# A change to a kernel

A Trainium2 kernel in raw Bass. Each change is traced through the code before it is run; then its result is given, and at the end why.

## The inputs

From the reference program:

~~~python
kernel_name = 'mk_seq_preln_d1_jaxref_r8_7ce3b1'
~~~

The reference program's inputs, by name, type and shape:

~~~text
L0_attn_x: float32 [4, 1024, 128]
L0_attn_Wqkv: float32 [128, 384]
L0_attn_Wout: float32 [128, 128]
L0_ffn_group_centroids: float32 [8, 128]
L0_ffn_expert_centroids: float32 [32, 128]
L0_ffn_bias: float32 [32]
L0_ffn_wg: float32 [32, 128, 256]
L0_ffn_wu: float32 [32, 128, 256]
L0_ffn_wd: float32 [32, 256, 128]
L0_ffn_sg: float32 [128, 256]
L0_ffn_su: float32 [128, 256]
L0_ffn_sd: float32 [256, 128]
~~~

## The kernel

This version passes the check below. Parts that the changes do not touch are left out, as marked.

~~~python
from collections import namedtuple
from contextlib import ExitStack
import concourse.bass as bass
from concourse import mybir
F32 = mybir.dt.float32
F32R = mybir.dt.float32r
BF16 = mybir.dt.bfloat16
U32 = mybir.dt.uint32
ALU = mybir.AluOpType
ACT = mybir.ActivationFunctionType
AX = mybir.AxisListType
P = 128
H, DH, WIN = 16, 8, 64
HALF = DH // 2
STRIP = 64
NS = P // STRIP
NG = H // NS
Q_PARTS = (0, 1, 2, 0, 1, 0)
K_PARTS = (0, 0, 0, 1, 1, 2)
PEN_ROW = len(Q_PARTS) * DH
PW = 2 * P
NX = 4
NU = PW // P * H // 4
NEG = -1e30
NE, NGR, TOPG, TOPK = 32, 8, 4, 4
# ... lines 26 to 31 left out
def constants(N, T):
# ... lines 33 to 35 left out
    theta = (1.0 / np.float32(10000.0) ** (np.arange(HALF, dtype=np.float32) / np.float32(HALF))).astype(np.float32)
    freq = (np.arange(T).astype(np.float32)[None, :] * theta[p % HALF][:, None]).astype(np.float32)
    sign = np.where(p % DH < HALF, -1.0, 1.0)[:, None]
    kb = np.arange(P)[None, :]
    head_rows = np.zeros((P, NG), np.float32)
    for s in range(NS):
        for part in range(2):
            head_rows[STRIP * s + part * NG:STRIP * s + (part + 1) * NG] = np.eye(NG)
    fields = {
        "ident": np.eye(P),
        "before": (p[:, None] < p[None, :]),
# ... lines 47 to 53 stand in the diff
        "limit": np.tile((np.arange(NE) + 1) * cap, (P, 1)),
        "pair": ((p[:, None, None] * (N // P) + np.arange(N // P)[None, :, None]) * TOPK + np.arange(TOPK)).reshape(P, -1),
        "cos": np.cos(freq),
        "sin": np.sin(freq) * sign,
    }
    at, where = 0, {}
# ... lines 60 to 62 left out
    return np.concatenate([np.asarray(a, np.float32) for a in fields.values()], 1), where, cap
def block_kernel(nc, x, w_qkv, w_out, group_c, expert_c, bias, w_g, w_u, w_d, s_g, s_u, s_d, const, out, where, cap):
    BT, T, D = x.shape
    N = BT * T
    NT = N // P
    NP = N // PW
    NSLOT = NE * cap
    ST = cap // P
    ROW = D + 2
    OOB = float(1 << 20)
    QK_SCALE = float(DH) ** -0.5
    CH = cap // 2
    TAB = where["cos"][0]
    SHARED_EARLY = 2
    NR = 16
# ... lines 78 to 84 stand in the diff
    slots_d = nc.dram_tensor("expert_slots", [NSLOT, ROW], F32, kind="Internal").ap()
    pairs_d = nc.dram_tensor("pair_results", [N * TOPK, D], F32, kind="Internal").ap()
    qk_d = nc.dram_tensor("rotated_parts", [D, 6, N], BF16, kind="Internal").ap()
    slots_v = slots_d.rearrange("(e p j) c -> e p (j c)", p=P, j=ST)
    pairs_v = pairs_d.rearrange("(p t k) d -> t p (k d)", p=P, k=TOPK)
    with ExitStack() as ctx:
        def sb(name, shape, dt=F32, stack=None):
            return (stack or ctx).enter_context(nc.sbuf_tensor(name, shape, dt))
        def sem(name):
            return ctx.enter_context(nc.semaphore(name))
        bank = [ctx.enter_context(nc.psum_tensor(f"bank{i}", [P, 512], F32)) for i in range(8)]
# ... lines 96 to 99 left out
        def field(name):
            at, n = where[name]
            return cst[:, at:at + n]
        ident = field("ident")
        numbers = field("numbers")
        pair = field("pair")
        wqkv = sb("wqkv", [P, 3 * D])
        wsw = sb("wsw", [P, 2 * D])
# ... lines 108 to 114 stand in the diff
        mT = sb("mT", [P, PW], BF16)
        cent = sb("cent", [NGR + NE, D])
        cent_sq = sb("cent_sq", [NGR + NE, D])
# ... lines 118 to 134 left out
        r1 = sb("r1", [P, 2, PW])
        parts = sb("parts", [P, 3, 2, PW], BF16)
# ... lines 137 to 139 left out
        pvT = sb("pvT", [P, 2, 512])
# ... lines 141 to 145 left out
        es = sb("es", [P, 2, NE])
# ... lines 147 to 159 left out
        marks = sb("marks", [P, 2, 3, NE], BF16)
# ... lines 161 to 170 left out
        fill = sb("fill", [P, ST, ROW])
        zero = sb("zero", [P, TOPK * D])
# ... lines 173 to 175 left out
        with ExitStack() as attention_only:
            qS = sb("qS", [P, NX, NG, PW], BF16, attention_only)
            kS = sb("kS", [P, NX, NG, WIN + PW], BF16, attention_only)
            pt = sb("pt", [P, NU, 512], F32, attention_only)
            vals = sb("vals", [P, 2, 2, 2, H, 32], F32, attention_only)
# ... lines 181 to 184 left out
        yout = sb("yout", [P, 2, ST, D])
        rload = sb("rload", [P, NR, TOPK, D])
        results = [rload[:, 2 * c:2 * c + 2] for c in range(NR // 2)]
# ... lines 188 to 194 stand in the diff
        xgT_done xgT_hi xgT_lo wgu_hi wgu_lo gu_done h_act h_mul down_done y_evac ypair_ready yidx_ready half_sum comb_step stored""".split()
        S = namedtuple("Semaphores", names)(*[sem(n) for n in names])
        strips = [sem(f"strips{b}") for b in range(NX)]
# ... lines 198 to 203 left out
        def wait(eng, s, value):
            if not (isinstance(value, int) and value < 1):
                eng.wait_ge(s, value)
        def hold(eng):
            eng.nop(nofuse=True)
# ... lines 209 to 230 left out
        def _(sp):
            sp.dma_start(x_all[:, 0:4, :], x_v[:, 0:4, :]).then_inc(S.x_first, 16)
            sp.dma_start(cst[:, :], const[:, 0:TAB]).then_inc(S.const_loaded, 16)
            sp.dma_start(tabs[:, :, :], const[:, TAB:TAB + 2 * T].rearrange("p (w t) -> p w t", w=2))\
              .then_inc(S.tab_loaded, 16)
            sp.wait_ge(S.wqkv_loaded, 16)
            sp.dma_start(x_all[:, 4:NT, :], x_v[:, 4:NT, :]).then_inc(S.x_loaded, 16)
            def load_wgu(e, c):
                sp.dma_start(wgu[:, c, 0], w_g[e]).then_inc(wgu_arrived[c], 16)
                sp.dma_start(wgu[:, c, 1], w_u[e]).then_inc(wgu_arrived[c], 16)
            def load_wdn(e, c):
# ... lines 242 to 258 stand in the diff
                lead = WIN if m % NX else 0
                sp.wait_ge(S.split_hi, m + 1)
                sp.wait_ge(S.split_mid, m + 1)
                sp.wait_ge(S.split_lo, m + 1)
                sp.dma_start(qk_d[:, :, cols], parts[:, :, :, :].rearrange("p a w t -> p (a w) t"))\
                  .then_inc(S.qk_written, 16)
                wait(sp, S.p2_scores, NU * (m - NX + 1))
                sp.wait_ge(S.qk_written, 16 * (m + 1))
                for s in range(NS):
                    for r in range(len(Q_PARTS)):
                        rows = slice(STRIP * s + DH * r, STRIP * s + DH * (r + 1))
                        sp.dma_start(qS[rows, m % NX, :, :], by_strip[s, 2 * Q_PARTS[r], :, :, cols])\
                          .then_inc(strips[m % NX], 16)
# ... lines 272 to 280 stand in the diff
                if m == NX:
                    sp.dma_start(sgw[:, :], s_g).then_inc(S.w_loaded, 16)
                    sp.dma_start(suw[:, :], s_u).then_inc(S.w_loaded, 16)
                    sp.dma_start(sdw[:, :, :], s_d.rearrange("(c p) n -> p c n", c=2)).then_inc(S.w_loaded, 16)
# ... lines 285 to 287 left out
            for b in range(NB):
                sp.wait_ge(dispatched[b], 16 * 2 * TOPK * len(range(b, NP, NB)))
            for e in range(2):
                load_slots(e, e)
            def reload(e, c):
                sp.wait_ge(S.xgT_done, 2 * (e - 1))
                sp.wait_ge(S.ypair_ready, e - 1)
                load_slots(e, c)
                sp.wait_ge(S.wgu_lo, e - 1)
                load_wgu(e, c)
            def reload_down(e, c):
                sp.wait_ge(S.down_done, e - 1)
# ... lines 300 to 308 left out
            for b in range(2):
                sp.wait_ge(y_sent[b], 16 * ST * (NE // 2))
            sp.wait_ge(S.zeroed, 16 * NZERO)
            pairs_in = pairs_d.rearrange("(p t k) d -> p t (k d)", p=P, k=TOPK)
            def load_results(q):
                c = q % (NR // 2)
                sp.dma_start(results[c].rearrange("p t k d -> p (t k d)"),
# ... lines 316 to 318 left out
            for q in range(NR // 2, NT // 2):
                sp.wait_ge(S.comb_step, CSTEPS * (q - NR // 2 + 1))
                load_results(q)
        @block.gpsimd
# ... lines 323 to 328 stand in the diff
            g.memset(zero[:, :], 0.0).then_inc(S.zero_done, 1)
            g.memset(xT_all[:, 0:WIN], 0.0).then_inc(S.fills, 1)
            g.memset(mp[:, :, :, :], 0.0).then_inc(S.fills, 1)
            def step(n, f, p, s, w, r, z):
                y = z - 1 if z is not None else NP - 1 if n is None and f is None and r is None else None
                if z == 0:
                    y = None
                def dispatch(m, j, k):
                    g.indirect_dma_start(
                        out=slots_d, out_offset=bass.IndirectOffsetOnAxis(ap=sidx[:, m % NB, j, k:k + 1], axis=0),
                        in_=xfe[:, m % NB, j, k, :], in_offset=None, bounds_check=NSLOT - 1,
                        oob_is_err=False).then_inc(dispatched[m % NB], 16)
                def paced(maxima_done):
# ... lines 342 to 349 stand in the diff
                        pool.wait_ge(S.cent_len, 1)
                    g.tensor_tensor(pn[:, n % 2], ve1[:, :], mhalf[:, 0:2], ALU.pow).then_inc(S.n_pow, 1)
                if n == 0:
                    pool.wait_ge(S.cent_sum, 1)
                    g.tensor_scalar(cent_n[:, 1:2], cent_n[:, 0:1], 1e-24, None, ALU.max).then_inc(S.cent_len, 1)
# ... lines 355 to 365 stand in the diff
                    if f is not None:
                        pool.wait_ge(S.rope_sum, f + 1)
                        hold(pool)
                    dispatch(y, 1, 3)
                if z is not None:
                    if z == 0:
                        pool.wait_ge(S.filled, 16 * NFILL)
                    pool.wait_ge(S.xf_copied, 3 * z + 3)
                    pool.wait_ge(S.xf_ready, 2 * z + 2)
                    pool.wait_ge(S.gate_done, 2 * z + 2)
                    pool.wait_ge(S.slot_ready, z + 1)
# ... lines 377 to 394 stand in the diff
                for c in range(2):
                    e = 2 * i + c
                    pool.wait_ge(S.yidx_ready, e + 1)
                    for j in range(ST):
                        pool.wait_ge(S.y_evac, ST * e + (j + 1))
                        hold(pool)
# ... lines 401 to 405 left out
        def _(act):
# ... lines 407 to 410 left out
            act.dma_start(wout[:, :], w_out).then_inc(S.attn_w_loaded, 16)
            act.dma_start(bias_b[:, :], bias.rearrange("(o e) -> o e", o=1).broadcast_to([P, NE]))\
               .then_inc(S.attn_w_loaded, 16)
# ... lines 414 to 422 stand in the diff
                        wait(act, S.pv_done, 2 * (s - 1) + (j + 1))
                        for st in range(NS):
                            u = 4 * j + NS * c + st
                            act.wait_ge(S.p2_scores, NU * s + (u + 1))
                            a.activation(pt[:, u], bank[2 + st][:, :], ACT.Exp, scale=QK_SCALE).then_inc(S.exp_done, 1)
                def values_out(j):
                    if s is not None:
                        act.wait_ge(S.pv_done, 2 * s + (j + 1))
                        wait(act, S.pvT_done, 2 * s - 1 + j)
                        a.copy(pvT[:, j], bank[6][:, :]).then_inc(S.pv_evac, 1)
# ... lines 433 to 438 stand in the diff
                    wait(act, S.gate_done, 2 * z)
                    for j in range(2):
                        a.activation(ex4[:, j], ed4[:, j], ACT.Exp, accum_out=exs[:, j:j + 1]).then_inc(S.gate_exp, 1)
                exponentials(0, 1)
                if w is not None:
                    act.wait_ge(S.oT_done, w + 1)
                    a.copy(oT[:, :], bank[7][:, 0:PW]).then_inc(S.oT_evac, 1)
                if f is not None:
# ... lines 447 to 452 stand in the diff
                        a.copy(xfe[:, r % NB, j, 1:TOPK, 0:D],
                               xfe[:, r % NB, j, 0:1, 0:D].broadcast_to([P, TOPK - 1, D])).then_inc(S.xf_copied, 1)
                    a.copy(xfe[:, r % NB, :, :, D:D + 1],
# ... lines 456 to 458 left out
                if r is not None:
                    act.wait_ge(S.xfT_done, r + 1)
                    a.copy(xfT_all[:, r * PW:(r + 1) * PW], bank[5][:, 0:PW]).then_inc(S.xfT_evac, 1)
                exponentials(1, 0)
# ... lines 463 to 469 stand in the diff
                    a.copy(vals[:, b, :, 1, :, 0:DH], new).then_inc(S.v_evac, 1)
                    a.copy(vals[WIN:P, b, :, 0, :, 0:DH], new[0:WIN]).then_inc(S.v_evac, 1)
                    a.copy(vals[0:WIN, b, 1, 0, :, 0:DH], new[WIN:P, 0]).then_inc(S.v_evac, 1)
                    if p:
                        act.wait_ge(S.v_evac, 3 * p)
                        a.copy(vals[0:WIN, b, 0, 0, :, 0:DH], vals[WIN:P, 1 - b, 1, 1, :, 0:DH]).then_inc(S.v_prev, 1)
# ... lines 476 to 481 stand in the diff
                    act.wait_ge(S.mT_done, p + 1)
                    wait(act, S.p2_scores, NU * p)
                    a.copy(mT[:, :], bank[7][:, :].bitcast(BF16)[:, 0:PW]).then_inc(S.mT_evac, 1)
# ... lines 485 to 492 left out
            def expert_step(en, e, ed):
# ... lines 494 to 498 left out
                if en is not None:
                    act.wait_ge(wgu_arrived[en.b], 32 * (en.half + 1))
                    wait(act, S.gu_done, 8 * (en.n - 1))
                    a.copy(wgu_parts[:, en.b, 0], wgu[:, en.b]).then_inc(S.wgu_hi, 1)
# ... lines 503 to 505 left out
                if ed is not None:
                    act.wait_ge(S.down_done, ed.n + 1)
                    wait(act, y_sent[ed.b], 16 * ST * ed.half)
# ... lines 509 to 522 left out
        def _(pe):
            mm = nc.tensor.matmul
            pe.wait_ge(S.const_loaded, 16)
            pe.wait_ge(S.wqkv_loaded, 16)
# ... lines 527 to 532 stand in the diff
                    for st in range(NS):
                        rows = slice(STRIP * st, STRIP * (st + 1))
                        for hb in range(2):
                            mm(bank[st][hb * WIN:(hb + 1) * WIN, :].rearrange("p (c j) -> p c j", c=4),
                               ident_b[rows, rows], maskq_b[rows, :].unsqueeze(1).broadcast_to([STRIP, 4, P]),
                               start=True, stop=False, skip_group_check=True)
                    for i in range(4):
                        for st in range(NS):
                            rows = slice(STRIP * st, STRIP * (st + 1))
                            for hb in range(2):
                                at = j * P + hb * WIN
                                last = mm(bank[st][hb * WIN:(hb + 1) * WIN, i * P:(i + 1) * P],
                                          qS[rows, p % NX, 4 * c + i, at:at + WIN],
                                          kS[rows, p % NX, 4 * c + i, at:at + P],
                                          start=False, stop=(i == 3), skip_group_check=True)
                            if i == 3:
# ... lines 549 to 554 stand in the diff
                    for st in range(NS):
                        rows = slice(STRIP * st, STRIP * (st + 1))
                        mm(bank[2 + st][:, :].rearrange("p (c j) -> p c j", c=4), maskq_b[rows, :],
                           eye2_b[rows, :].unsqueeze(1).broadcast_to([STRIP, 4, P]),
                           start=True, stop=False, skip_group_check=True)
                    for i in range(4):
                        for st in range(NS):
                            rows = slice(STRIP * st, STRIP * (st + 1))
                            mm(bank[2 + st][:, i * P:(i + 1) * P], pick[rows, 4 * c + i, :], mT[rows, j * P:(j + 1) * P],
                               start=False, stop=False, skip_group_check=True)
                    for i in range(4):
                        for hb in range(2):
                            for st in range(NS):
                                rows = slice(STRIP * st, STRIP * (st + 1))
                                at = j * P + hb * WIN
                                last = mm(bank[2 + st][:, i * P + hb * WIN:i * P + (hb + 1) * WIN],
                                          kS[rows, s % NX, 4 * c + i, at:at + P],
                                          qS[rows, s % NX, 4 * c + i, at:at + WIN], start=False,
                                          stop=(i == 3 and hb == 1), skip_group_check=True)
                                if i == 3 and hb == 1:
                                    last.then_inc(S.p2_scores, 1)
                def weighted_values(j, c):
                    pe.wait_ge(S.exp_done, NU * s + 4 * j + NS * (c + 1))
                    if c == 0:
                        wait(pe, S.pv_evac, 2 * s + j)
                        wait(pe, S.onorm, 2 * s)
                    for i in range(0, 4, 2):
                        for hb in range(2):
                            for ii in (i, i + 1):
                                for st in range(NS):
                                    h = NS * (4 * c + ii) + st
                                    at = ii * P + hb * WIN
                                    to = h // 4 * P + hb * WIN
                                    last = mm(bank[6][32 * (h % 4):32 * (h % 4 + 1), to:to + WIN],
                                              vals[:, s % 2, j, hb, h, :], pt[:, 4 * j + NS * c + st, at:at + WIN],
# ... lines 590 to 607 stand in the diff
                    wait(pe, S.rope_s, f)
# ... lines 609 to 630 stand in the diff
                    if z is not None:
                        pe.wait_ge(S.pos_read, z + 1)
                    if s is not None:
                        pe.wait_ge(S.v_evac, 3 * s + 3)
                    wait(pe, S.rope_c, f)
                    cols = xT_all[:, WIN + f * PW:WIN + (f + 1) * PW]
                    for c in range(2):
                        last = mm(bank[4][:, c * PW:(c + 1) * PW], wqkv[:, c * D:(c + 1) * D], cols, start=True, stop=True)
                    last.then_inc(S.proj_done, 1)
                    for c in range(2):
                        last = mm(bank[5][:, c * PW:(c + 1) * PW], wsw[:, c * D:(c + 1) * D], cols, start=True, stop=True)
                    last.then_inc(S.proj_done, 1)
                    if f == 0:
# ... lines 644 to 657 stand in the diff
                    pe.wait_ge(S.onorm, 2 * w + 2)
                    for j in range(2):
                        last = nc.tensor.transpose(bank[7][:, j * P:(j + 1) * P], on[:, j], ident)
                    last.then_inc(S.oT_done, 1)
                if s is not None:
                    pe.wait_ge(S.v_evac, 3 * s + 3)
                    wait(pe, S.v_prev, s)
                    weighted_values(0, 0)
                    weighted_values(0, 1)
                if p is not None:
                    first_scores(1, 0)
                if w is not None:
                    pe.wait_ge(S.oT_evac, w + 1)
                    for j in range(2):
                        last = mm(bank[7][:, PW + j * D:PW + (j + 1) * D], oT[:, j * P:(j + 1) * P], wout[:, :],
                                  start=True, stop=True)
                    last.then_inc(S.wout_done, 1)
                if r is not None:
# ... lines 676 to 680 left out
                    for j in range(2):
                        last = nc.tensor.transpose(bank[5][:, j * P:(j + 1) * P], xfe[:, r % NB, j, 0, 0:D], ident)
                    last.then_inc(S.xfT_done, 1)
                if s is not None:
                    second_scores(1, 0)
                if p is not None:
                    if f is not None:
                        pe.wait_ge(S.rope_c, f + 1)
                    if z is not None:
                        pe.wait_ge(S.pos_read, z + 1)
                    wait(pe, S.v_evac, 3 * p)
                    for j in range(2):
                        at = WIN + p * PW + j * P
                        last = mm(bank[4][:, j * D:(j + 1) * D], xT_all[:, at:at + P], wqkv[:, 2 * D:3 * D],
                                  start=True, stop=True)
                    last.then_inc(S.v_done, 1)
                if p is not None:
                    first_scores(1, 1)
                if r is not None:
                    pe.wait_ge(S.xfT_evac, r + 1)
                    for j in range(2):
                        at = PW + j * (NGR + NE)
                        last = mm(bank[5][:, at:at + NGR + NE], xfT_all[:, r * PW + j * P:r * PW + (j + 1) * P],
                                  centT[:, :], start=True, stop=True)
                    last.then_inc(S.router_done, 1)
# ... lines 706 to 709 left out
                if p is not None:
# ... lines 711 to 713 left out
                    for j in range(2):
                        last = nc.tensor.transpose(bank[7][:, :].bitcast(BF16)[:, j * P:(j + 1) * P],
# ... lines 716 to 725 left out
            def shared_step(m, md):
# ... lines 727 to 735 left out
                if md is not None:
                    pe.wait_ge(S.sh_mul, 2 * md.n + 2)
                    wait(pe, S.sh_added, md.n - 1)
                    for j in range(4):
                        for h in range(2):
                            last = mm(bank[4 + md.b][:, j * D:(j + 1) * D], sact[:, md.b, h, j * P:(j + 1) * P],
                                      sdw[:, h, :], start=(h == 0), stop=(h == 1))
                    last.then_inc(S.sh_down, 1)
            shared_steps(shared_step, 0, SHARED_EARLY)
            pe.wait_ge(S.sh_added, SHARED_EARLY)
            def expert_step(en, e, ed):
                def gate_up(ch):
                    for h in range(2):
                        for w in range(2):
                            wait(pe, (S.h_act, S.h_mul)[w],
                                 4 * e.n + (2 * ch + h - 1) if not isinstance(e.n, int) or e.n else 2 * ch + h - 1)
                            for wp, xp in ((0, 0), (0, 1), (1, 0)):
                                last = mm(bank[2 + 2 * w + h][:, 0:CH],
# ... lines 754 to 756 left out
                            last.then_inc(S.gu_done, 1)
# ... lines 758 to 770 left out
                if ed is not None:
                    pe.wait_ge(wdn_arrived[ed.b], 16 * (ed.half + 1))
                    pe.wait_ge(S.h_mul, 4 * ed.n + 4)
                    wait(pe, S.y_evac, ST * ed.n)
                    for j in range(ST):
                        for h in range(2):
                            last = mm(bank[6 + j // 4][:, j % 4 * D:(j % 4 + 1) * D],
                                      hact[:, ed.b, h, j * P:(j + 1) * P], wdn[:, ed.b, h, :],
                                      start=(h == 0), stop=(h == 1))
                    last.then_inc(S.down_done, 1)
# ... lines 781 to 783 left out
            pe.wait_ge(S.h_act, 4 * NE)
            pe.wait_ge(S.h_mul, 4 * NE)
            shared_steps(shared_step, SHARED_EARLY, N // 512)
# ... lines 787 to 793 stand in the diff
                row = lambda t: x_all[:, t, :]
                by_group = lambda ap: ap.rearrange("p j (g e) -> p j g e", g=NGR)
                by_head = lambda bk: bk[:, :].rearrange("p (h d) -> p h d", h=H)
                def first_stats():
# ... lines 798 to 801 left out
                    for j in range(2):
                        dve.wait_ge(S.ln1, 6 * n + 1 + j)
                        hold(dve)
# ... lines 805 to 809 left out
                def first_norm():
                    dve.wait_ge(S.n_pow, n + 1)
                    wait(dve, S.xnT_done, n)
                    for j in range(2):
                        v.tensor_scalar(xn[:, j], row(2 * n + j), mv1[:, n % 2, j, 0:1], pn[:, n % 2, j:j + 1],
                                        ALU.subtract, ALU.mult).then_inc(S.xn_ready, 1)
                def maxima(j, c):
                    for st in range(NS):
                        u = 4 * j + NS * c + st
                        dve.wait_ge(S.p1_scores, NU * p + (u + 1))
                        v.tensor_reduce(mx[:, j, st, 4 * c:4 * c + 4], bank[st][:, :].rearrange("p (c j) -> p c j", c=4),
                                        AX.X, ALU.max).then_inc(S.p1_reduced, 1)
                top = mx[:, :, :, :].rearrange("p j s g -> p (j s) g")
                minus_part = lambda part: mp[:, :, :, part * NG:(part + 1) * NG].rearrange("p j s g -> p (j s) g")
                def minus():
# ... lines 825 to 831 stand in the diff
                                           ALU.subtract).then_inc(S.negm, 1)
                def rotate():
                    at = f % NX * PW
                    if f == 0:
                        dve.wait_ge(S.tab_loaded, 16)
                    for q, (t, bk, done) in enumerate(((ta, bank[4], S.rope_c), (tb, bank[5], S.rope_s))):
                        dve.wait_ge(S.proj_done, 2 * f + 1 + q)
                        v.tensor_tensor(t[:, :, :], bk[:, :].rearrange("p (c t) -> p c t", c=2),
                                        tabs[:, q:q + 1, at:at + PW].broadcast_to([P, 2, PW]), ALU.mult).then_inc(done, 1)
# ... lines 841 to 844 left out
                def rest():
                    dve.wait_ge(S.split_hi, f + 1)
                    wait(dve, S.split_mid, f)
                    v.tensor_tensor(r1[:, :, :], rr[:, :, :], parts[:, 0], ALU.subtract).then_inc(S.split_rest, 1)
                def low():
                    dve.wait_ge(S.split_mid, f + 1)
                    v.tensor_tensor(parts[:, 2], r1[:, :, :], parts[:, 1], ALU.subtract).then_inc(S.split_lo, 1)
                def normalise():
                    for j in range(2):
                        dve.wait_ge(S.pvT_done, 2 * w + j + 1)
                        v.reciprocal(rec[:, j], by_head(bank[7 - j])[:, :, DH]).then_inc(S.recip, 1)
                    wait(dve, S.oT_done, w)
                    for j in range(2):
                        dve.wait_ge(S.recip, 2 * w + j + 1)
                        v.tensor_tensor(on[:, j].rearrange("p (h d) -> p h d", h=H), by_head(bank[7 - j])[:, :, 0:DH],
                                        rec[:, j].unsqueeze(2).broadcast_to([P, H, DH]), ALU.mult).then_inc(S.onorm, 1)
                def add_attention():
                    dve.wait_ge(S.wout_done, w + 1)
                    xs = x_all[:, 2 * w:2 * w + 2, :]
                    v.tensor_tensor(xs, xs, bank[7][:, PW:2 * PW].rearrange("p (j d) -> p j d", j=2), ALU.add)\
                     .then_inc(S.x1_ready, 1)
                def second_stats():
                    dve.wait_ge(S.x1_ready, w + 1)
                    for j in range(2):
                        hold(dve)
                        v.bn_stats(st2[:, j], row(2 * w + j)).then_inc(S.ln2, 1)
                    for j in range(2):
                        dve.wait_ge(S.ln2, 8 * w + 1 + j)
                        hold(dve)
                        v.bn_aggr(mv2[:, w % 2, j], st2[:, j]).then_inc(S.ln2, 1)
                def lengths():
                    var = mv2[:, w % 2, :, 1]
                    dve.wait_ge(S.ln2, 8 * w + 4)
                    wait(dve, S.w_pow, w)
                    v.tensor_scalar(pin[:, 0], var, EPS, None, ALU.add).then_inc(S.ln2, 1)
                    dve.wait_ge(S.ln2, 8 * w + 5)
                    v.reciprocal(ve[:, 0], pin[:, 0]).then_inc(S.ln2, 1)
# ... lines 882 to 885 left out
                def second_norm():
# ... lines 887 to 927 left out
                def experts():
                    dve.wait_ge(S.route, 16 * r + 10)
                    for j in range(2):
                        hold(dve)
                        v.max(em8[:, j], es[:, j]).then_inc(S.route, 1)
                    for j in range(2):
                        dve.wait_ge(S.route, 16 * r + 11 + j)
                        hold(dve)
                        v.max_index(ei8[:, j], em8[:, j], es[:, j]).then_inc(S.route, 1)
# ... lines 937 to 939 left out
                def mark():
# ... lines 941 to 945 left out
                    wait(dve, S.pos_done, r - 1)
                    with nc.allow_low_precision("marks are 0 or 1"):
                        v.tensor_reduce(marks[:, r % 2, 1:3], oh[:, :, :, :].rearrange("p j k e -> p j e k"), AX.X, ALU.add)\
                         .then_inc(S.sel_ready, 1)
                def totals():
                    dve.wait_ge(S.sel_ready, r + 1)
                    wait(dve, S.acc_ready, r)
                    wait(dve, S.pos_done, r)
                    with nc.allow_low_precision("whole numbers under 256"):
                        v.tensor_reduce(marks[:, 1 - r % 2, 0], marks[:, r % 2].rearrange("p a e -> p e a"), AX.X, ALU.add)\
                         .then_inc(S.acc_ready, 1)
                def places():
                    dve.wait_ge(S.pos_done, z + 1)
                    both = bank[4][:, 0:2 * NE].rearrange("p (j e) -> p j e", j=2)
# ... lines 960 to 962 left out
                    v.scalar_tensor_tensor(place[:, :, :], over[:, :, :], OOB, both, ALU.mult, ALU.add)\
                     .then_inc(S.pos_read, 1)
                def chosen():
                    dve.wait_ge(S.pos_read, z + 1)
                    v.tensor_tensor(ohp[:, :, :, :], oh[:, :, :, :],
                                    place[:, :, :].unsqueeze(2).broadcast_to([P, 2, TOPK, NE]), ALU.mult).then_inc(S.slots, 1)
# ... lines 969 to 974 left out
                def gates():
# ... lines 976 to 978 left out
                    v.tensor_tensor(xfe[:, z % NB, :, :, D + 1], ex4[:, :, :],
                                    exr[:, :].unsqueeze(2).broadcast_to([P, 2, TOPK]), ALU.mult).then_inc(S.gate_done, 1)
                def at(m, operation, *args):
# ... lines 982 to 1010 stand in the diff
                    into = wsw[:, :].rearrange("p (m c i) -> p m c i", c=2, i=HALF)
                    given = wqkv[:, 0:2 * D].rearrange("p (m c i) -> p m c i", c=2, i=HALF)
# ... lines 1013 to 1015 left out
                    dve.wait_ge(S.strip_zero, 1)
                    v.tensor_copy(kS[:, 0, :, 0:WIN], field("pen").unsqueeze(2).broadcast_to([P, NG, WIN]))\
                     .then_inc(S.strip_pen, 1)
                if f == 0:
                    for copy in (v.tensor_copy(ident_b[:, :], ident),
                                 v.tensor_copy(before_b[:, :], field("before")),
# ... lines 1022 to 1024 left out
                        copy.then_inc(S.casts, 1)
# ... lines 1026 to 1028 left out
                    v.tensor_copy(centT[:, :], bank[0][:, 0:NGR + NE]).then_inc(S.centT_evac, 1)
# ... lines 1030 to 1122 left out
~~~

## The check

Each version is built for the chip and then run in the instruction-level simulator with its race detector on. The run must end, and the outputs must be finite and agree with the reference within bounds. A version can fail by a data race, a semaphore race, a deadlock, NaN or inf, wrong values, a read of memory that it has not written, or a refusal by the build. The simulator fills memory that was never written with NaN and refuses most reads of bytes that still belong to an earlier tile. The race detector takes semaphore waits and drains, with what follows from them, as order. Queue order serves between TensorE's matmuls and transposes, except in the row-tile case below; on another engine it does not order a compute instruction's write after an earlier compute instruction's read, whatever the distance. It also counts as data races, when nothing orders them, two engines on one PSUM bank and 32-partition quadrant, reads included; two matmuls from different row tiles of one tiling mode into one bank and quadrant; and two Pool instructions in which different Q7 cores both read or both write the same 16 partitions, the cores being counted from each operand's start partition. A wait on an engine's compute instruction covers its earlier compute instructions. Most reads of SBUF or PSUM bytes last written under another tensor's name are refused, padding included.

## Change 1, to the kernel above

~~~diff
--- before.py
+++ after.py
@@ -47,7 +47,7 @@
         "maskq": np.where((kb > p[:, None] % WIN) & (kb <= p[:, None] % WIN + WIN), 0.0, NEG),
         "eye2": (kb % WIN == p[:, None] % WIN),
         "head_rows": head_rows,
-        "one": (p % STRIP == PEN_ROW)[:, None],
+        "zero": np.zeros((P, 1)),
         "pen": np.where(p % STRIP == PEN_ROW, NEG, 0.0)[:, None],
         "numbers": np.tile(np.arange(NE), (P, 1)),
         "first": np.tile(np.arange(NE) * (cap // P), (P, 1)),
@@ -78,7 +78,7 @@
     CSTEPS = 2
     NB = 3
     NZERO = NT
-    NFILL = NE
+    NFILL = 8
     assert D == P and cap % P == 0 and NT % 2 == 0 and H * DH == D and T % PW == 0 and T // PW == NX
     x_v = x.rearrange("b (t p) d -> p (b t) d", p=P)
     out_v = out.rearrange("b (t p) d -> p (b t) d", p=P)
@@ -108,7 +108,8 @@
         wout = sb("wout", [P, D])
         ident_b = sb("ident_b", [P, P], BF16)
         before_b = sb("before_b", [P, P], BF16)
-        ones_b = sb("ones_b", [P, P], BF16)
+        ones_wide = sb("ones_wide", [P, PW], BF16)
+        ones_b = ones_wide[:, 0:P]
         maskq_b = sb("maskq_b", [P, P], BF16)
         eye2_b = sb("eye2_b", [P, P], BF16)
         pick = sb("pick", [P, NG, P], BF16)
@@ -188,7 +189,7 @@
         names = """const_loaded tab_loaded x_first x_loaded wqkv_loaded attn_w_loaded w_loaded cent_loaded fill_done zero_done
         filled zeroed cent_sum cent_len cent_unit centT_done centT_evac casts pick_cast fills swapped strip_ones strip_zero
         strip_pen ln1 n_pow xn_ready xnT_done xnT_evac proj_done rope_c rope_s rope_sum split_hi split_rest split_mid split_lo
-        qk_written v_done v_evac v_prev p1_scores p1_reduced negm mT_done mT_evac
+        qk_written v_done v_evac v_prev vals_zero p1_scores p1_reduced negm mT_done mT_evac
         p2_scores exp_done pv_done pv_evac pvT_done recip onorm oT_done oT_evac wout_done x1_ready ln2 w_pow xf_ready xf_copied
         xfT_done xfT_evac router_done sc_ready route gate_exp gate_done sel_ready acc_ready pos_done
         pos_read slots slot_ready sh_gu sh_act sh_mul sh_down sh_added
@@ -242,17 +243,16 @@
                 sp.dma_start(wdn[:, c], w_d[e].rearrange("(h p) n -> p h n", p=P)).then_inc(wdn_arrived[c], 16)
             def load_slots(e, c):
                 sp.dma_start(xg[:, c].rearrange("p j c -> p (j c)"), slots_v[e]).then_inc(xg_arrived[c], 16)
-            def fill_slots(es):
-                for e in es:
-                    sp.dma_start(slots_v[e], fill[:, :, :].rearrange("p j c -> p (j c)")).then_inc(S.filled, 16)
             def zero_pairs(ts):
                 for t in ts:
                     sp.dma_start(pairs_v[t], zero[:, :]).then_inc(S.zeroed, 16)
             by_strip = qk_d.rearrange("(g s d) a t -> s a d g t", s=NS, d=DH)
-            sp.wait_ge(S.fill_done, 3)
-            fill_slots(range(8))
-            sp.wait_ge(S.strip_ones, 1)
-            sp.wait_ge(S.strip_zero, 1)
+            sp.wait_ge(S.strip_zero, 2)
+            sp.wait_ge(S.casts, 1)
+            for s in range(NS):
+                at = STRIP * s + PEN_ROW
+                sp.dma_start(qS[at:at + 1].rearrange("p x g t -> p (x g) t"),
+                             ones_wide[at:at + 1, :].unsqueeze(1).broadcast_to([1, NX * NG, PW])).then_inc(S.strip_ones, 16)
             sp.wait_ge(S.strip_pen, 1)
             for m in range(NP):
                 cols = slice(m * PW, (m + 1) * PW)
@@ -272,9 +272,7 @@
                         sp.dma_start(kS[rows, m % NX, :, WIN - lead:WIN + PW],
                                      by_strip[s, 2 * K_PARTS[r] + 1, :, :, m * PW - lead:(m + 1) * PW])\
                           .then_inc(strips[m % NX], 16)
-                if m < 3:
-                    fill_slots(range(8 + 8 * m, 16 + 8 * m))
-                elif m < 11:
+                if 3 <= m < 11:
                     if m == 3:
                         sp.wait_ge(S.zero_done, 1)
                     zero_pairs(range(4 * (m - 3), 4 * (m - 2)))
@@ -323,6 +321,7 @@
         def _(pool):
             g = nc.gpsimd
             g.memset(mhalf[:, :], -0.5).then_inc(S.cent_len, 1)
+            g.memset(qS[:, :, :, :].rearrange("p x g t -> p (x g t)").bitcast(F32), 0.0).then_inc(S.strip_zero, 1)
             g.memset(fill[:, :, 0:D], 0.0).then_inc(S.fill_done, 1)
             g.memset(fill[:, :, D:D + 1], OOB).then_inc(S.fill_done, 1)
             g.memset(fill[:, :, D + 1:ROW], 0.0).then_inc(S.fill_done, 1)
@@ -342,8 +341,6 @@
                     if p is not None:
                         pool.wait_ge(S.p1_reduced, NU * p + maxima_done)
                         hold(pool)
-                if y is not None:
-                    dispatch(y, 1, 0)
                 if n is not None:
                     pool.wait_ge(S.ln1, 6 * n + 6)
                     if n == 0:
@@ -355,11 +352,14 @@
                     pool.wait_ge(S.cent_len, 2)
                     g.tensor_tensor(cent_n[:, 2:3], cent_n[:, 1:2], mhalf[0:NGR + NE, 0:1], ALU.pow)\
                      .then_inc(S.cent_len, 1)
-                    g.memset(vals[:, :, :, :, :, :], 0.0).then_inc(S.fills, 1)
-                    pool.wait_ge(S.fills, 3)
+                    pool.wait_ge(S.vals_zero, 1)
                     g.memset(vals[:, :, :, :, :, DH:DH + 1], 1.0).then_inc(S.fills, 1)
                 if y is not None:
                     paced(2)
+                    dispatch(y, 1, 0)
+                    if z is not None:
+                        pool.wait_ge(S.pos_read, z + 1)
+                        hold(pool)
                     dispatch(y, 1, 1)
                     paced(4)
                     dispatch(y, 1, 2)
@@ -377,18 +377,20 @@
                     hold(pool)
                     paced(6)
                     dispatch(z, 0, 0)
+                    if w is not None:
+                        pool.wait_ge(S.ln2, 8 * w + 4)
+                        hold(pool)
+                    dispatch(z, 0, 1)
+                    if n is not None:
+                        pool.wait_ge(S.xn_ready, 2 * n + 2)
+                        hold(pool)
+                    dispatch(z, 0, 2)
+                    paced(8)
+                    dispatch(z, 0, 3)
                 if w is not None:
                     pool.wait_ge(S.ln2, 8 * w + 8)
                     g.tensor_tensor(pout[:, w % 2], pin[:, :, :], mhalf[:, :].rearrange("p (a j) -> p a j", a=2), ALU.pow)\
                      .then_inc(S.w_pow, 1)
-                if z is not None:
-                    dispatch(z, 0, 1)
-                    paced(8)
-                    dispatch(z, 0, 2)
-                    if f is not None:
-                        pool.wait_ge(S.split_lo, f + 1)
-                        hold(pool)
-                    dispatch(z, 0, 3)
             attention_steps(step)
             pool.wait_ge(S.zeroed, 16 * NZERO)
             with pool.Fori(0, NE // 2) as i:
@@ -414,9 +416,14 @@
             act.wait_ge(S.cent_loaded, 32)
             a.activation(cent_sq[:, :], cent[:, :], ACT.Square, accum_out=cent_n[:, 0:1]).then_inc(S.cent_sum, 1)
             act.wait_ge(S.const_loaded, 16)
-            a.copy(qS[:, :, :, :].rearrange("p x g t -> p (x g t)"),
-                   field("one").broadcast_to([P, NX * NG * PW])).then_inc(S.strip_ones, 1)
-            a.copy(pick[:, :, :], field("head_rows").unsqueeze(2).broadcast_to([P, NG, P])).then_inc(S.pick_cast, 1)
+            a.copy(vals[:, :, :, :, :, :].rearrange("p x j b h c -> p (x j b h c)"),
+                   field("zero").broadcast_to([P, 2 * 2 * 2 * H * 32])).then_inc(S.vals_zero, 1)
+            def fill_slots(i):
+                per = NE // NFILL
+                act.dma_start(slots_v[i * per:(i + 1) * per].rearrange("e p c -> p e c"),
+                              fill[:, :, :].rearrange("p j c -> p (j c)").unsqueeze(1)
+                              .broadcast_to([P, per, ST * ROW])).then_inc(S.filled, 16)
+            act.wait_ge(S.fill_done, 3)
             def step(n, f, p, s, w, r, z):
                 def exponentials(j, c):
                     if s is not None:
@@ -433,6 +440,8 @@
                 if f is not None:
                     act.wait_ge(S.xnT_done, f + 1)
                     a.copy(xT_all[:, WIN + f * PW:WIN + (f + 1) * PW], bank[5][:, 0:PW]).then_inc(S.xnT_evac, 1)
+                if f is not None and f < 3:
+                    fill_slots(3 * f)
                 exponentials(0, 0)
                 if z is not None:
                     act.wait_ge(S.route, 16 * z + 15)
@@ -447,6 +456,8 @@
                     act.wait_ge(S.rope_sum, f + 1)
                     wait(act, S.qk_written, 16 * f)
                     a.copy(parts[:, 0], rr[:, :, :]).then_inc(S.split_hi, 1)
+                if f is not None and f < 3:
+                    fill_slots(3 * f + 1)
                 if r is not None:
                     act.wait_ge(S.xf_ready, 2 * r + 2)
                     for j in range(2):
@@ -463,7 +474,8 @@
                 if p is not None:
                     act.wait_ge(S.v_done, p + 1)
                     if p == 0:
-                        act.wait_ge(S.fills, 4)
+                        act.wait_ge(S.vals_zero, 1)
+                        act.wait_ge(S.fills, 3)
                     wait(act, S.pv_done, 2 * (p - 1))
                     new = bank[4][:, 0:PW].rearrange("p (j h d) -> p j h d", j=2, h=H)
                     b = p % 2
@@ -476,6 +488,10 @@
                 if f is not None:
                     act.wait_ge(S.split_rest, f + 1)
                     a.copy(parts[:, 1], r1[:, :, :]).then_inc(S.split_mid, 1)
+                if f == 1:
+                    a.copy(pick[:, :, :], field("head_rows").unsqueeze(2).broadcast_to([P, NG, P])).then_inc(S.pick_cast, 1)
+                if f is not None and f < 2:
+                    fill_slots(3 * f + 2)
                 exponentials(1, 1)
                 values_out(1)
                 if p is not None:
@@ -527,6 +543,12 @@
             def step(n, f, p, s, w, r, z):
                 def first_scores(j, c):
                     u = NU * p + 4 * j + NS * c
+                    if u == 0:
+                        pe.wait_ge(S.casts, 6)
+                        pe.wait_ge(S.centT_evac, 1)
+                        pe.wait_ge(S.strip_ones, 16 * NS)
+                        pe.wait_ge(S.strip_zero, 2)
+                        pe.wait_ge(S.strip_pen, 1)
                     if u == NU * p:
                         pe.wait_ge(strips[p % NX], 16 * 2 * NS * len(Q_PARTS) * (p // NX + 1))
                     wait(pe, S.p1_reduced, u)
@@ -549,6 +571,10 @@
                                 last.then_inc(S.p1_scores, 1)
                 def second_scores(j, c):
                     u = NU * s + 4 * j + NS * c
+                    if u == 0:
+                        pe.wait_ge(S.pick_cast, 1)
+                        pe.wait_ge(S.fills, 3)
+                        pe.wait_ge(S.attn_w_loaded, 16 * 2)
                     if u == NU * s:
                         pe.wait_ge(S.mT_evac, s + 1)
                     wait(pe, S.exp_done, u)
@@ -590,18 +616,7 @@
                                               start=True, stop=True)
                     if c == 1:
                         last.then_inc(S.pv_done, 1)
-                if p is not None:
-                    first_scores(0, 0)
-                if w is not None:
-                    pe.wait_ge(S.pv_evac, 2 * w + 2)
-                    pe.wait_ge(S.mT_evac, min(w + 2, NP))
-                    wait(pe, S.x1_ready, w)
-                    for j in range(2):
-                        for q in range(4):
-                            last = nc.tensor.transpose(bank[7 - j][:, q * P:(q + 1) * P], pvT[:, j, q * P:(q + 1) * P],
-                                                       ident)
-                        last.then_inc(S.pvT_done, 1)
-                if f is not None:
+                def norm_turned():
                     pe.wait_ge(S.xn_ready, 2 * f + 2)
                     if z is not None:
                         pe.wait_ge(S.sc_ready, 2 * z + 2)
@@ -609,22 +624,7 @@
                     for j in range(2):
                         last = nc.tensor.transpose(bank[5][:, j * P:(j + 1) * P], xn[:, j], ident)
                     last.then_inc(S.xnT_done, 1)
-                if z is not None:
-                    pe.wait_ge(S.sel_ready, z + 1)
-                    wait(pe, S.acc_ready, z)
-                    pe.wait_ge(S.v_evac, 3 * min(z + 4, NP))
-                    both = bank[4][:, 0:2 * NE].rearrange("p (j e) -> p j e", j=2)
-                    m = marks[:, z % 2]
-                    mm(both, before_b[:, :], m[:, 1:3], start=True, stop=False, skip_group_check=True)
-                    mm(both, ones_b[:, :], m[:, 0:1].broadcast_to([P, 2, NE]), start=False, stop=False,
-                       skip_group_check=True)
-                    mm(both[:, 1], ones_b[:, :], m[:, 1], start=False, stop=True, skip_group_check=True)\
-                      .then_inc(S.pos_done, 1)
-                if s is not None:
-                    second_scores(0, 0)
-                if p is not None:
-                    first_scores(0, 1)
-                if f is not None:
+                def projection():
                     pe.wait_ge(S.xnT_evac, f + 1)
                     if f == 0:
                         pe.wait_ge(S.swapped, 2)
@@ -644,14 +644,39 @@
                         pe.wait_ge(S.cent_unit, 1)
                         nc.tensor.transpose(bank[0][:, 0:NGR + NE], cent_sq[:, :], ident[0:NGR + NE, 0:NGR + NE])\
                           .then_inc(S.centT_done, 1)
-                        pe.wait_ge(S.casts, 6)
-                        pe.wait_ge(S.pick_cast, 1)
-                        pe.wait_ge(S.centT_evac, 1)
-                        pe.wait_ge(S.fills, 4)
-                        pe.wait_ge(S.attn_w_loaded, 16 * 2)
-                        pe.wait_ge(S.strip_ones, 1)
-                        pe.wait_ge(S.strip_zero, 1)
-                        pe.wait_ge(S.strip_pen, 1)
+                if f is not None and s is None:
+                    norm_turned()
+                    projection()
+                if p is not None:
+                    first_scores(0, 0)
+                if w is not None:
+                    pe.wait_ge(S.pv_evac, 2 * w + 2)
+                    pe.wait_ge(S.mT_evac, min(w + 2, NP))
+                    wait(pe, S.x1_ready, w)
+                    for j in range(2):
+                        for q in range(4):
+                            last = nc.tensor.transpose(bank[7 - j][:, q * P:(q + 1) * P], pvT[:, j, q * P:(q + 1) * P],
+                                                       ident)
+                        last.then_inc(S.pvT_done, 1)
+                if f is not None and s is not None:
+                    norm_turned()
+                if s is not None:
+                    second_scores(0, 0)
+                if z is not None:
+                    pe.wait_ge(S.sel_ready, z + 1)
+                    wait(pe, S.acc_ready, z)
+                    pe.wait_ge(S.v_evac, 3 * min(z + 4, NP))
+                    both = bank[4][:, 0:2 * NE].rearrange("p (j e) -> p j e", j=2)
+                    m = marks[:, z % 2]
+                    mm(both, before_b[:, :], m[:, 1:3], start=True, stop=False, skip_group_check=True)
+                    mm(both, ones_b, m[:, 0:1].broadcast_to([P, 2, NE]), start=False, stop=False,
+                       skip_group_check=True)
+                    mm(both[:, 1], ones_b, m[:, 1], start=False, stop=True, skip_group_check=True)\
+                      .then_inc(S.pos_done, 1)
+                if p is not None:
+                    first_scores(0, 1)
+                if f is not None and s is not None:
+                    projection()
                 if s is not None:
                     second_scores(0, 1)
                 if w is not None:
@@ -787,7 +812,7 @@
         @block.vector
         def _(dve):
             v = nc.vector
-            v.memset(ones_b[:, :], 1.0).then_inc(S.casts, 1)
+            v.memset(ones_wide[:, :], 1.0).then_inc(S.casts, 1)
             v.memset(kS[:, :, :, :], 0.0).then_inc(S.strip_zero, 1)
             dve.wait_ge(S.x_first, 16)
             def step(n, f, p, s, w, r, z):
@@ -825,7 +850,7 @@
                     dve.wait_ge(S.p1_reduced, NU * (p + 1))
                     wait(dve, S.mT_done, p)
                     if p == 0:
-                        dve.wait_ge(S.fills, 4)
+                        dve.wait_ge(S.fills, 3)
                     v.tensor_scalar(minus_part(0), top, -1.0, None, ALU.mult).then_inc(S.negm, 1)
                     dve.wait_ge(S.negm, 2 * p + 1)
                     v.scalar_tensor_tensor(minus_part(1), top, -1.0, minus_part(0), ALU.mult,
@@ -982,29 +1007,38 @@
                     if m is not None:
                         operation(*args)
                 at(n, first_stats)
+                if s is None:
+                    at(f, rotate)
+                    at(f, rest)
+                    at(n, first_norm)
+                    at(f, low)
                 at(p, maxima, 0, 0)
                 at(w, normalise)
                 at(z, places)
                 at(z, chosen)
-                at(z, gates)
                 at(z, slot_numbers)
                 at(p, maxima, 0, 1)
-                at(f, rotate)
+                if s is not None:
+                    at(f, rotate)
+                at(z, gates)
                 at(p, maxima, 1, 0)
-                at(f, rest)
+                if s is not None:
+                    at(f, rest)
                 at(w, add_attention)
                 at(w, second_stats)
                 at(r, scores)
                 at(r, groups)
-                at(n, first_norm)
+                if s is not None:
+                    at(n, first_norm)
                 at(p, maxima, 1, 1)
                 at(p, minus)
                 at(w, lengths)
                 at(r, masked)
-                at(f, low)
-                at(w, second_norm)
                 at(r, experts)
                 at(r, mark)
+                if s is not None:
+                    at(f, low)
+                at(w, second_norm)
                 at(r, totals)
                 if n == 0:
                     dve.wait_ge(S.wqkv_loaded, 16)
~~~

### Trace

1. The hunks in order.
 - `constants`: field `one` becomes `zero`, a [P,1] column of zeros.
 - `NFILL` goes from NE=32 to 8.
 - `ones_b` becomes a view of the new `ones_wide` [P,256] BF16.
 - New semaphore `vals_zero`.
 - SP: `fill_slots` removed. SP waits `strip_zero`≥2 and `casts`≥1, then sends two DMAs of ones into the `qS` row PEN_ROW, `strip_ones` +16 each. The m<3 fills go.
 - Pool: a `qS` memset (`strip_zero` +1) is added, the `vals` zero memset goes, and dispatches move with new pacing waits.
 - ACT: `vals` zeroing replaces the `qS` fill, `fill_slots` issues from the ACT queue, and `pick` is copied at f==1.
 - PE: startup waits move into `first_scores`/`second_scores`; `norm_turned`/`projection` run early when s is None; the position matmuls move after `second_scores(0,0)`.
 - DVE: memset of `ones_wide`, fills≥3, reordering of step functions.

2. Fill counts. ACT sends `fill_slots(3*f)` and `3*f+1` for f=0,1,2, and `3*f+2` for f=0,1: indices 0,3,6; 1,4,7; 2,5. That is 0..7, eight DMAs, each of per=4 experts, so 32 experts. Pool waits `filled` ≥ 16*8=128 at z==0. All eight full increments are needed for 128, so the shared semaphore is sound.
 The shapes are `slots_v[4i:4i+4]` as "p c" per e, giving [P,4,ST*ROW], against `fill` broadcast to [P,4,ST*ROW]. They agree. The source is guarded by `act.wait_ge(S.fill_done, 3)`, which names Pool's three memsets.

3. `qS` ones. Pool's memset views `qS` (4*8*256=8192 BF16) as 4096 F32, so a whole word count. `strip_zero` gets +1 from Pool and +1 from DVE's `kS` memset. Is that a semaphore race?
 SP waits for 2, needing both. PE's `first_scores` waits 2, needing both. DVE waits `dve.wait_ge(S.strip_zero, 1)` before `v.tensor_copy(kS[:, 0, :, 0:WIN], field("pen")...)`. That line is printed as context and unchanged. In the old code only DVE's memset of `kS` incremented it, so 1 meant `kS` was zeroed.

4. In the new code Pool's `g.memset(qS...).then_inc(S.strip_zero, 1)` is the second Pool instruction, and nothing orders it against DVE's `v.memset(kS[:, :, :, :], 0.0).then_inc(S.strip_zero, 1)`. Value 1 can therefore be reached by the `qS` memset alone while `kS` is still being written. DVE's wait of 1 can be met by either increment, which is exactly the check's semaphore race.
 Could something between the memset and that wait already order DVE's own memset? DVE issues the memset of `ones_wide`, then `kS`, then `dve.wait_ge(S.x_first, 16)`, then step n=0 with `first_stats`, and inside it waits `ln1` ≥ 6n+1+j.

5. "A wait on an engine's compute instruction covers its earlier compute instructions." `first_stats` waits on `ln1` ("dve.wait_ge(S.ln1, 6 * n + 1 + j)") for bn_stats, DVE instructions issued after the `kS` memset. Their completion covers the earlier `kS` memset. Therefore, when DVE reaches the `strip_zero`≥1 wait, its own `kS` memset has provably completed, provided the `strip_zero` block comes after `first_stats` in the step. It does: the block stands under `if n == 0:`, after the `at(...)` list whose first entry is `at(n, first_stats)`.

6. Data order is therefore kept: the `kS` memset is before the `kS` pen copy. As to the semaphore, when the wait executes, DVE's own increment is already in, so the value is at least 1 before the wait and the Pool increment cannot be what releases it early. Whether the detector calls this a race turns on whether it sees an unordered increment that could have met the wait. DVE's increment is ordered before the wait through `ln1`; Pool's is unordered with it, but the wait of 1 is met on every schedule without it. A later increment above a satisfied threshold is ordinary for a counter; even so, 1 can be formed by Pool's alone on the counter's own terms. The exposure stays open as the main one.

7. `casts`: SP waits `casts`≥1. DVE alone increments it, the first being `v.memset(ones_wide...)`. The DMA reads one partition of `ones_wide`, broadcast to [1,32,256], into `qS[at:at+1]` as [1,32,256]; `rearrange("p (x g) t")` is contiguous. It writes partitions 48 and 112. The `qS` strip rows are 64s+8r up to 64s+47, so they are disjoint from PEN_ROW. Both DMAs follow `strip_zero`≥2. Closed by `pe.wait_ge(S.strip_ones, 16 * NS)` = 32, both DMAs in full.

8. `vals`. ACT's copy of zeros uses `field("zero")` after `const_loaded`; the `zero` column precedes `cos`, so it lies in `cst[:, :TAB]`. The name also denotes `zero = sb("zero")`, but `field` looks up `where`, so there is no clash. Count: 2*2*2*16*32=4096 elements, and `vals` is [P,2,2,2,16,32], the same.
 Pool waits `vals_zero`≥1, then memsets the ones column, which makes `fills` 3. Pool's `fills` are: xT_all 1, mp 2, vals 3. ACT's v copies wait `vals_zero` and `fills`≥3. DVE's `minus` waits 3 (was 4), covering the `mp` memset. PE's `second_scores` waits 3, before the weighted values. Was there any other user of fills≥4? None is printed.

9. `pick`. ACT copies it at f==1 and PE waits `pick_cast` at second_scores u==0 with s=0. Under pipelining, s=0 falls in some later step: `values_out` in the s step needs `mT` of step p. If f leads p by one and p leads s by one, f=1 is the step of p=0 and s=0 the next. PE's `first_scores` does not use `pick`. The wait is then behind an ACT instruction in an earlier step, so there is no cycle. The offsets are in `attention_steps`, which is left out.

10. Startup PE order. With s None, PE runs `norm_turned` and `projection` before `first_scores(0,0)`. DVE matches: rotate, rest, first_norm, low come before `maxima(0,0)`. For f=0: xnT needs `xn_ready`≥2, from `first_norm` of n=0 in the step before. At f=0, n=1: DVE does rotate (proj_done), rest (split_hi from ACT), then `first_norm`, which waits `xnT_done`≥1, already given.
 `low` waits `split_mid`≥f+1, ACT's `parts[:,1]` copy. In ACT's order that copy stands after `if p is not None: act.wait_ge(S.v_done, p+1)` and the v copies. At the f=1 step with p=0 and s None, DVE holds at `low` before `maxima(0,0)`.

11. Does ACT's `split_mid` then depend on `maxima`? ACT waits `v_done`≥1 for p=0. PE's `v_done` comes after `first_scores(0,0)`, `(0,1)` and `(1,0)`. `first_scores` does `wait(pe, S.p1_reduced, u)`; u = 8p+4j+2c with NU=256//128*16//4=8. For p=0: (0,0) u=0, no wait; (0,1) u=2 needs `p1_reduced`≥2, which only `maxima(0,0)` gives. DVE's `maxima(0,0)` stands behind `low`, which waits `split_mid`≥2, which ACT gives only after `v_done`≥1.

12. Does ACT's order really put the v copies before `split_mid`? In the hunk at 463-469, `if p is not None: act.wait_ge(S.v_done, p + 1)` precedes. Lines 476-481 then hold `if f is not None: act.wait_ge(S.split_rest, f+1); a.copy(parts[:, 1]...)`. Yes, it follows in program order, and ACT is in-order. So if a step exists with f and p set and s None, the cycle is: DVE low → ACT split_mid → ACT v_done → PE first_scores(0,1) → p1_reduced 2 → DVE maxima.

13. Is there such a step? The stage order is in `attention_steps`, left out. Clues: NX=4 `strips` buffers, and `pe.wait_ge(S.v_evac, 3 * min(z + 4, NP))` at z, so p = z+3 in z's step or thereabouts; `mT_evac` min(w+2,NP) at w gives p=w+2, s=w+1. So p=s+1, w=s-1. For f: `if z == 0` and `lead`; in `projection`, s present waits `v_evac` 3s+3, meaning p=s already evacuated. 
 `second_scores(0,0)` waits `mT_evac`≥s+1, while PE's mT transposes for p are issued late in the step. So s cannot share its number with p, and the step with p=0 has s None. `first_scores(0,0)` opens by waiting for `strips` of p, fed by `split_lo` of f=p through SP. In the old DVE order `low` came after `maxima(1,1)`, so f must also lead p. The SP code runs m up to at least 10, so NP>10 and f is still set when p=0. The step f≥1, p=0, s None therefore exists.

14. Walk that step, taking f=p+1=1 (a larger lead changes only the numbers). PE: `norm_turned`, `projection`, `first_scores(0,0)`, `second_scores` skipped, then `first_scores(0,1)` waits `p1_reduced`≥2. DVE: `rotate`, `rest`, `first_norm` pass, then `low` stops at `split_mid`≥2. ACT: `split_hi` done, then the wait `v_done`≥1. PE emits `v_done` only after (0,1) and (1,0). Could the v matmuls be ahead? They are printed after `second_scores(1, 0)`. Could `maxima(0,0)` run elsewhere? It is printed once, after the early block. The cycle closes. In the old order `low` came after all `maxima`, which freed it.

15. Remaining places. Pool's `dispatch(z,0,2)` waits `xn_ready` 2n+2; DVE's `first_norm` needs `xnT_done` n, not z's dispatch. The moved position matmuls and `gates` do not touch the p=0 step. `ones_wide` adds 256 bytes per partition, a small growth.

16. Weighing. The DVE/ACT/PE cycle at p=0 is certain on every schedule, since three in-order queues wait on each other. The shared `strip_zero` count is met earlier, but DVE's own increment is ordered before its wait through `ln1`, so it is only a possible semaphore race. The forecast is a hang in the first step that has p but no s.

Verdict before the run: it deadlocks (chance of passing: 8 in 100).

### Result

The version deadlocked.

~~~text
DeadlockException: Deadlock detected!
simulate(): machine quiescent with 55 timeline(s) still parked — deadlock:
  core 0 I-122: parked on SemWait { wait: SyncWait { sync_type: semaphore, id: 135, ant_name: Some("split_mid"), wait_mode: sem_ge_imm, wait_value: Some(3), wait_reg: None }, receive_overhead_ns: 0 }
  core 0 I-1548: parked on SemWait { wait: SyncWait { sync_type: semaphore, id: 138, ant_name: Some("v_done"), wait_mode: sem_ge_imm, wait_value: Some(1), wait_reg: None }, receive_overhead_ns: 4 }
  core 0 I-2698: parked on SemWait { wait: SyncWait { sync_type: semaphore, id: 143, ant_name: Some("p1_reduced"), wait_mode: sem_ge_imm, wait_value: Some(2), wait_reg: None }, receive_overhead_ns: 29 }
~~~

## Trying a fix

Steps 11 to 14 found this cycle: `split_mid` 3 is what DVE's `low` waits for at f=2 (the printed I-122 is SP's wait for the same count at m=2), `v_done` 1 is ACT at p=0, `p1_reduced` 2 is PE's `first_scores(0, 1)`. `low` must follow the maxima once p exists. Step 4's `strip_zero` wait of 1 must become 2.

~~~diff
--- before.py
+++ after.py
@@ -1012,5 +1012,6 @@
                     at(f, rest)
                     at(n, first_norm)
-                    at(f, low)
+                    if p is None:
+                        at(f, low)
                 at(p, maxima, 0, 0)
                 at(w, normalise)
@@ -1037,5 +1038,5 @@
                 at(r, experts)
                 at(r, mark)
-                if s is not None:
+                if p is not None:
                     at(f, low)
                 at(w, second_norm)
@@ -1048,5 +1049,5 @@
                         v.tensor_copy(into[:, :, c], given[:, :, 1 - c]).then_inc(S.swapped, 1)
                     dve.wait_ge(S.const_loaded, 16)
-                    dve.wait_ge(S.strip_zero, 1)
+                    dve.wait_ge(S.strip_zero, 2)
                     v.tensor_copy(kS[:, 0, :, 0:WIN], field("pen").unsqueeze(2).broadcast_to([P, NG, WIN]))\
                      .then_inc(S.strip_pen, 1)
~~~

At p=0 the maxima now free PE to reach `v_done`, and ACT then gives `split_mid` before `low` asks. Each f still runs `low` once. Waiting for 2 counts both `strip_zero` increments, and Pool's `qS` memset needs nothing from DVE. The remaining risk lies in later steps that the deadlock hid, chiefly the moved dispatches, `gates` and position matmuls, whose guards are partly left out. Chance of passing: 82 in 100.

The patched version passed the check.

The run confirms the cure: with `p` set, `low` again follows the maxima, and only that early call is given up. The patched version was not run on a chip. "must become 2" is false: `first_norm` at n=0 waits `n_pow`, whose Pool instruction follows the `qS` memset, so both `strip_zero` increments precede the wait. That edit adds no order, and no run tested it alone. Two claims of the try were also too strict. At `p` = 0, `v_done` needs `p1_reduced` only up to 4, for `first_scores(1, 0)`, so `low` need only follow `maxima(0, 0)` and `maxima(0, 1)`. Nothing makes `split_mid` arrive "before `low` asks"; it is enough that its producer no longer needs anything that stands behind `low`.

## Why change 1 failed

On in-order queues, a wait must not stand ahead of work that its own producer needs, through however many engines. The rule comes from the code's waits and order; the Trainium skill's page "PSUM — Partial Sum Buffer" calls the ScalarE and VectorE queues strict FIFO and has matmuls start in program order. Before the change, `at(f, low)` followed all the `maxima`. A chip would hang too (not run).

The trace in hindsight. Steps 10 to 14 decided it.

False:
- Step 10, "At the f=1 step with p=0": f is 2 there. Step 11's "waits `split_mid`≥2" should accordingly be 3. Step 14 took f=1 too, but allowed a larger lead.
- Step 13, "p = z+3 in z's step": the position matmuls wait `v_evac` for blocks 0 to z+3 before that step's v matmuls, so the current `p` is at least z+4.
- Step 4, "which is exactly the check's semaphore race", and step 6, "Pool's is unordered with it": DVE's own increment is in through `ln1`, as step 5 found, and Pool's through `n_pow`, on which `first_norm` waits before the `strip_zero` wait. The count is already 2 there. Step 16 repeats the doubt as "a possible semaphore race".

Step 9's lead of one was conditional and also misses. Steps 9 and 13 rested on the left-out `attention_steps`; the message confirms that a step with `f`, `p` = 0 and `s` None exists.

To carry over. When a pipeline function that waits on another engine is moved earlier in one engine's step order, follow its producer's place in that engine's own order, in particular in the first steps where some stages are None, and see whether it stands behind a wait fed by what the move now delays.
